# A change to a kernel

A Trainium2 kernel in raw Bass. Each change is traced through the code before it is run; then its result is given, and at the end why.

## The inputs

From the reference program:

~~~python
kernel_name = 'mk_sandwich_d2_jaxref_r8_13e0ee'
~~~

The reference program's inputs, by name, type and shape:

~~~text
L0_attn_hidden_states: float32 [4, 256, 256]
L0_attn_w_k: float32 [512, 256]
L0_attn_w_v: float32 [512, 256]
L0_attn_w_lmk: float32 [32, 256]
L0_attn_w_q_retr: float32 [32, 256]
L0_attn_w_q: float32 [2048, 256]
L0_attn_w_o: float32 [256, 2048]
L0_attn_g_chunk_norm: float32 [256]
L0_attn_g_k_norm: float32 [128]
L0_attn_g_pre_retr: float32 [256]
L0_attn_g_q_retr: float32 [32]
L0_attn_g_lmk: float32 [32]
L0_attn_g_pre: float32 [256]
L0_attn_g_q_norm: float32 [128]
L0_ffn_gate_w: float32 [32, 256]
L0_ffn_gate_b: float32 [32]
L0_ffn_w_gate: float32 [32, 256, 128]
L0_ffn_b_gate: float32 [32, 128]
L0_ffn_w_up: float32 [32, 256, 128]
L0_ffn_b_up: float32 [32, 128]
L0_ffn_w_down: float32 [32, 128, 256]
L0_ffn_b_down: float32 [32, 256]
L1_attn_W: float32 [256, 256]
L1_attn_b: float32 [256]
L1_ffn_w_gate: int8 [256, 1024]
L1_ffn_w_up: int8 [256, 1024]
L1_ffn_w_down: int8 [1024, 256]
L1_ffn_s_gate: float32 [1024]
L1_ffn_s_up: float32 [1024]
L1_ffn_s_down: float32 [256]
~~~

## The kernel

This version passes the check below. Parts that the changes do not touch are left out, as marked.

~~~python
from contextlib import ExitStack
# ... lines 2 to 7 stand in the diff
ACT = mybir.ActivationFunctionType
AX = mybir.AxisListType.X
P = 128
NT = 8
D = 256
HD = 128
H = 16
HKV = 4
# ... lines 16 to 23 stand in the diff
        self.used, self.value = False, 0
class Queue:
    def __init__(self, sem):
        self.sem, self.items = sem, []
    def __call__(self, fn, *deps):
        op = Op(self, self.sem, 1)
        self.items.append((flat(deps), fn, op))
        return op
    def dma(self, sem, fn, *deps):
        op = Op(self, sem, 16)
        op.used = True
        self.items.append((flat(deps), fn, op))
        return op
    def write(self, eng):
        seen = {}
        for deps, fn, op in self.items:
            for d in deps:
                if seen.get(id(d.sem), 0) < d.value:
                    eng.wait_ge(d.sem, d.value)
                    seen[id(d.sem)] = d.value
            ins = fn(eng)
            if op.used:
                ins.then_inc(op.sem, op.step)
# ... lines 47 to 57 left out
def number(queues):
    counts = {}
    for q in queues:
        for _, _, op in q.items:
# ... lines 62 to 68 stand in the diff
            return ctx.enter_context(nc.sbuf_tensor(name, shape, dt))
        def sem(name):
            return ctx.enter_context(nc.semaphore(name))
        pe, dve, act, pool, sp = (Queue(sem(n)) for n in ("s_pe", "s_dve", "s_act", "s_pool", "s_sp"))
        ps = [ctx.enter_context(nc.psum_tensor(f"ps{i}", [P, 512], F32)) for i in range(8)]
        free = [None] * 8
        X = sb("X", [P, NT, D])
# ... lines 76 to 93 stand in the diff
        gl_s = sb("gl_s", [32, 2])
        gw_s = sb("gw_s", [P, 2, E])
        ones = sb("ones", [P, P])
        mh = sb("mh", [P, 64])
        st = sb("st", [P, 8, NT, 6])
# ... lines 99 to 108 stand in the diff
            for s in shape:
# ... lines 110 to 116 stand in the diff
                a = a.rearrange("p (a b c) -> p a b c", b=shape[1], c=shape[2])
            return a
        ident = cs[:, 0:128]
        mask = cs[:, 128:192].rearrange("p (t c) -> p t c", c=8)
# ... lines 121 to 123 left out
        ld = {}
        def load(name, dst, src, *deps, q=sp):
            ld[name] = q.dma(sem("d_" + name), lambda e: e.dma_start(dst, src), *deps)
            return ld[name]
        hs_v = hs.rearrange("(t p) d -> p t d", p=P)
        for b in range(4):
            load(f"x{b}", X[:, 2 * b:2 * b + 2, :], hs_v[:, 2 * b:2 * b + 2, :])
            if b == 0:
                load("cst", cs[:, :], cst)
# ... lines 133 to 145 stand in the diff
            for t in range(t0, t1):
                a = dve(lambda e, t=t: e.bn_stats(st[:, n, t, :], src(t)), deps)
                a = dve(lambda e, t=t: e.bn_aggr(mv[:, n, t, :], st[:, n, t, :]), a)
            a = dve(lambda e: e.tensor_scalar(ve[:, n, t0:t1], mv[:, n, t0:t1, 1], EPS, None, ALU.add), a)
# ... lines 150 to 152 left out
        def rsqrt(dst, src, n, scale, *deps):
            a = dve(lambda e: e.tensor_scalar(src, src, scale, EPS, ALU.mult, ALU.add), deps)
            m = mh[:, 0:n]
            if len(dst.shape) == 3:
                m = m.rearrange("p (a b) -> p a b", b=dst.shape[2])
# ... lines 158 to 164 stand in the diff
        k_glq = dve(lambda e: e.tensor_scalar(glq, gl_s[:, 0:1], gl_s[:, 1:2], 32 ** -0.5, ALU.mult, ALU.mult), ld["gl"])
# ... lines 166 to 173 stand in the diff
        lqs = small(8, 64)
        lqq = small(8, 32)
        ssr, rr = small(8), small(8)
        ssq, rq = small(8, 16), small(8, 16)
        e_H, e_x1, e_sq, e_kT, e_V = [None] * 8, [None] * 8, [None] * 8, [None] * 8, [None] * 8
        e_xT, e_c = [None] * 4, [None] * 2
# ... lines 180 to 212 left out
        def pre_d(g):
            s = slice(4 * g, 4 * g + 4)
            a = rsqrt(cc[:, s], ssx[:, s], 4, 1.0 / D, e_sq[4 * g:4 * g + 4])
            a2 = dve(lambda e: e.tensor_tensor(c2[:, s], cc[:, s], cc[:, s], ALU.mult), a)
# ... lines 217 to 223 left out
        pre_d(0)
        pre_d(1)
# ... lines 226 to 243 stand in the diff
            a = dve(lambda e: e.tensor_scalar(ssk[:, t, :], ssk[:, t, :], c2[:, t:t + 1], EPS, ALU.mult, ALU.add), a, e_c[t // 4])
            k_pow[t] = pool(lambda e: e.tensor_tensor(rk[:, t, :], ssk[:, t, :], mh[:, 0:4], ALU.pow), a, k_mh)
        def k_b(t):
            kb, j = t % 4, t % 2
# ... lines 248 to 251 left out
            def trk(e):
                for h in range(4):
                    i = e.transpose(ps[kb][:, h * 128:h * 128 + 128], kh[:, j, h * 128:h * 128 + 128], ident)
                return i
# ... lines 256 to 262 stand in the diff
                k_a(t)
# ... lines 264 to 269 stand in the diff
            bank = 6 + i % 2
            sl = b % 2
            def f(e):
                for u in range(2):
                    for kt in range(2):
                        ii = e.matmul(ps[bank][:, u * 256:u * 256 + 256], lhsT=wq_s[:, kt, (2 * i + u) * 128:(2 * i + u) * 128 + 128],
# ... lines 276 to 283 stand in the diff
            bank = 6 + i % 2
            def g(e):
                for j in range(2):
                    for u in range(2):
                        ii = e.matmul(ps[bank][:, j * 2 + u:j * 2 + u + 1], lhsT=sq[:, i % 2, u * 256 + j * 128:u * 256 + j * 128 + 128],
# ... lines 289 to 299 left out
        free[7] = e_lq
# ... lines 301 to 320 left out
        free[0] = a
# ... lines 322 to 333 left out
        free[0] = k_lmT
# ... lines 335 to 344 left out
        free[0] = a
# ... lines 346 to 366 left out
        NU = len(units)
        u_S, u_P, u_T, u_F, u_O, u_Z = {}, {}, {}, {}, {}, {}
        pr_free, PT_free, oT_free = [None] * RU, [None] * 2, [None] * 2
        e_o = {}
        e_h2, e_xT2 = [None] * 8, [None] * 8
        def views(u):
            t, hd, n = units[u]
            nh, nk = len(hd), 32 * n
            return t, hd, n, nh, nk, pr[:, u % RU, 0:nh * nk]
        def s_score(u):
            t, hd, n, nh, nk, pv = views(u)
# ... lines 378 to 385 stand in the diff
                qT_free[sl] = m
            S = ps[bank][:, 0:nh * nk].rearrange("p (a s) -> p a s", s=32)
            mm = mx[:, u % RU, 0:nh * n]
            a = dve(lambda e: e.tensor_reduce(mm, S, AX, ALU.max), m)
# ... lines 390 to 395 left out
        def s_weigh(u):
            t, hd, n, nh, nk, pv = views(u)
# ... lines 398 to 404 left out
        def s_flip(u):
# ... lines 406 to 409 left out
            def f(e):
                for x, (lo, hi) in enumerate(parts):
                    for i in range(nh):
                        ii = e.transpose(ps[bank][0:hi - lo, x * 256 + i * 128:x * 256 + i * 128 + 128], pv[:, i * nk + lo:i * nk + hi], ident)
                return ii
            tp = pe(f, u_P[u], free[bank])
# ... lines 416 to 422 left out
        def s_value(u):
            t, hd, n, nh, nk, pv = views(u)
            parts, ev, w = u_T[u]
# ... lines 426 to 436 stand in the diff
        def s_out(t):
            def f(e):
                for h in range(H):
                    ii = e.matmul(ps[5][:, 0:256], lhsT=oT[:, t % 2, h, :], rhs=wo_s[:, h, :], start=h == 0, stop=h == H - 1)
                return ii
# ... lines 442 to 446 left out
        def finish(n, t, z):
            a = stats(n, t, t + 1, lambda t: Y[:, t, :], z)
            a = normal(n, t, Y[:, t, :], Y[:, t, :], dve, a)
            return pool(lambda e: e.tensor_tensor(X[:, t, :], X[:, t, :], Y[:, t, :], ALU.add), a)
        def flip(n, t, src, bank, deps, dst=None):
            def tr(e):
                for kt in range(2):
                    i = e.transpose(ps[bank][:, kt * 128:kt * 128 + 128], src[:, kt * 128:kt * 128 + 128], ident)
                return i
            tp = pe(tr, deps, free[bank])
            c = act(lambda e: e.activation(xT[:, :, t * 128:t * 128 + 128], ps[bank][:, 0:256].rearrange("p (k q) -> p k q", k=2), ACT.Copy), tp)
# ... lines 458 to 463 stand in the diff
            v = {}
            def c1():
                v["a"] = stats(1, t, t + 1, lambda t: Y[:, t, :], u_Z[t])
            def c2():
                a = normal(1, t, Y[:, t, :], Y[:, t, :], dve, v["a"])
                e_o[t] = pool(lambda e: e.tensor_tensor(X[:, t, :], X[:, t, :], Y[:, t, :], ALU.add), a)
            def c3():
# ... lines 471 to 484 stand in the diff
                s_weigh(u - 1)
            if 3 <= u < NU + 3:
# ... lines 487 to 493 left out
                if 2 <= i <= 9:
                    q_b(b, i - 2)
# ... lines 496 to 624 stand in the diff
                bank = 4 + (half * 2 + o) % 4
                h5 = slice(half * 512, half * 512 + 512)
                def f(e, o=o, bank=bank, h5=h5):
                    for kt in range(2):
                        i = e.matmul(ps[bank][:, :], lhsT=Wt_s[:, kt, o * 128:o * 128 + 128], rhs=xT[:, kt, h5], start=kt == 0, stop=kt == 1)
                    return i
                m = pe(f, ld["W"], e_xT3[4 * half:4 * half + 4], free[bank])
                s = act(lambda e, o=o, bank=bank, h5=h5: e.activation(LM[:, o, h5], ps[bank][:, :], ACT.Sigmoid, bias=cl_b[:, o:o + 1]), m, pe_attn)
                free[bank] = s
                a = dve(lambda e, o=o, h5=h5: e.tensor_tensor(U[:, o, h5], LM[:, o, h5], xT[:, o, h5], ALU.mult), s)
# ... lines 635 to 665 stand in the diff
            h5 = slice(half * 512, half * 512 + 512)
            e_f = []
            for i8_ in range(8):
                gb, ub = i8_ % 2, 2 + i8_ % 2
                buf = i8_ % 2
                def mmf(bank, off, h5=h5):
                    def f(e):
                        for kt in range(2):
                            i = e.matmul(ps[bank][:, :], lhsT=wg4[:, kt, off:off + 128], rhs=xT[:, kt, h5], start=kt == 0, stop=kt == 1)
                        return i
                    return f
                mg = pe(mmf(gb, i8_ * 128), k_w4, e_xT4[4 * half:4 * half + 4], free[gb])
# ... lines 678 to 684 left out
            for j in range(4):
                t = 4 * half + j
                bank = 4 + j
                def f(e, j=j, bank=bank):
                    for i8_ in range(8):
                        i = e.matmul(ps[bank][:, 0:256], lhsT=FU[:, i8_, j * 128:j * 128 + 128], rhs=wd4[:, i8_, :], start=i8_ == 0, stop=i8_ == 7)
                    return i
# ... lines 692 to 696 left out
                outs.append(sp.dma(sem(f"d_o{t}"), lambda e, t=t: e.dma_start(out[t * 128:t * 128 + 128, :], X[:, t, :]), a))
# ... lines 698 to 704 left out
        def _(eng):
            pool.write(eng)
        @block.scalar
        def _(eng):
            act.write(eng)
        @block.vector
        def _(eng):
            dve.write(eng)
        @block.tensor
        def _(eng):
# ... lines 715 to 721 stand in the diff
    k = np.arange(8)[None, None, :]
    ok = (t % 2) * 128 + p >= (k + 1) * 32
    c[:, 128:192] = ok.reshape(128, 64)
    c[:, 192:256] = np.where(ok, 0.0, -1e30).reshape(128, 64)
    c[:, 256:264] = (~ok.any(-1)).reshape(128, 8)
    ind = np.zeros((128, 8, 32), np.float32)
    for tt in range(8):
# ... lines 729 to 734 stand in the diff
    def kt(w):
        return w.reshape(w.shape[0], 2, 128).transpose(2, 1, 0)
    def col(v):
        return v.reshape(-1, 128).T
    a = {}
    a["hs"] = x["L0_attn_hidden_states"].reshape(1024, 256)
    a["wA"] = kt(np.concatenate([x["L0_attn_w_q"], x["L0_attn_w_k"], x["L0_attn_w_v"], x["L0_attn_w_lmk"], x["L0_attn_w_q_retr"]], 0))
# ... lines 742 to 758 stand in the diff
    a["w8d"] = np.ascontiguousarray(x["L1_ffn_w_down"].reshape(8, 128, 256).transpose(1, 0, 2)).view(np.int32)
    a["cst"] = constants()
    return {k: np.ascontiguousarray(v) for k, v in a.items()}
def kernel(**inputs):
# ... lines 763 to 768 left out
    for name, a in layout({k: _np.asarray(v) for k, v in inputs.items()}).items():
        arrays[f"in_{name}"] = a
        args.append(nc.dram_tensor(f"in_{name}", a.shape, _mybir.dt.from_np(a.dtype), kind="ExternalInput").ap())
    args.append(nc.dram_tensor("out_0", (1024, 256), _mybir.dt.float32, kind="ExternalOutput").ap())
# ... lines 773 to 775 left out
~~~

## The check

Each version is built for the chip and then run in the instruction-level simulator with its race detector on. The run must end, and the outputs must be finite and agree with the reference within bounds. A version can fail by a data race, a semaphore race, a deadlock, NaN or inf, wrong values, a read of memory that it has not written, or a refusal by the build. The simulator fills memory that was never written with NaN and refuses most reads of bytes that still belong to an earlier tile.

## Change 1, to the kernel above

~~~diff
--- before.py
+++ after.py
@@ -2,6 +2,8 @@
 import concourse.bass as bass
 from concourse import mybir
 F32 = mybir.dt.float32
+BF16 = mybir.dt.bfloat16
+F16 = mybir.dt.float16
 I8 = mybir.dt.int8
 I32 = mybir.dt.int32
 ALU = mybir.AluOpType
@@ -16,8 +18,8 @@
 G = H // HKV
 E = 32
 INTER = 1024
+TILES = 63
 EPS = 1e-5
-NEXP = 2
 class Op:
     def __init__(self, queue, sem, step):
         self.queue, self.sem, self.step = queue, sem, step
@@ -62,7 +64,7 @@
             if op.used:
                 counts[id(op.sem)] = counts.get(id(op.sem), 0) + op.step
                 op.value = counts[id(op.sem)]
-def program(nc, hs, wA, woT, cols, gpre, sdown, gateb, gl, gwT, wgu, wdn, bdn, WT, w8gu, w8d, cst, out):
+def program(nc, hs, wA, woT, cols, gpre, sdown, gateb, gl, gwT, wex, b3, WT, w8gu, w8d, cst, out):
     ctx = ExitStack()
     with ctx:
         def sb(name, shape, dt=F32):
@@ -76,18 +78,21 @@
         Hh = sb("Hh", [P, NT, D])
         Y = sb("Y", [P, NT, D])
         xT = sb("xT", [P, 2, 1024])
-        wq_s = sb("wq_s", [P, 2, 3136])
+        W = sb("W", [P, E * 768])
+        wkv_s = W[:, 0:2176].rearrange("p (k n) -> p k n", k=2)
+        wq_s = W[:, 8192:12288].rearrange("p (k n) -> p k n", k=2)
+        qT1 = sb("qT1", [P, 4096])
+        qT = [W[:, 12288:16384].rearrange("p (h t) -> p h t", h=H), qT1[:, :].rearrange("p (h t) -> p h t", h=H)]
+        kT = [W[:, 16384 + 2048 * b:16384 + 2048 * b + 1024].rearrange("p (h t) -> p h t", h=HKV) for b in range(4)]
+        V = [W[:, 16384 + 2048 * (t // 2) + 1024 + 512 * (t % 2):16384 + 2048 * (t // 2) + 1536 + 512 * (t % 2)] for t in range(8)]
         wo_s = sb("wo_s", [P, H, D])
-        kT = sb("kT", [P, HKV, 1024])
-        V = sb("V", [P, NT, 512])
-        qT = sb("qT", [P, 2, H, 256])
         sq = sb("sq", [P, 2, 512])
         kh = sb("kh", [P, 2, 512])
-        pr = sb("pr", [P, 5, 448])
-        PT = sb("PT", [P, 2, 512])
+        pr = W[:, 5888:8128].rearrange("p (a n) -> p a n", a=5)
+        PT = W[:, 4864:5888].rearrange("p (a n) -> p a n", a=2)
         oT = sb("oT", [P, 2, H, P])
-        cs = sb("cs", [P, 128 + 64 + 64 + 8 + 256])
-        cl = sb("cl", [P, 90])
+        cs = sb("cs", [P, 889])
+        cl = sb("cl", [P, 24])
         gpre_s = sb("gpre_s", [P, D])
         sdn_s = sb("sdn_s", [P, D])
         gb_s = sb("gb_s", [P, E])
@@ -99,10 +104,9 @@
         mv = sb("mv", [P, 8, NT, 2])
         ve = sb("ve", [P, 8, NT])
         rs = sb("rs", [P, 8, NT])
-        sm = sb("sm", [P, 2560])
-        ewt = sb("ewt", [P, NEXP, 768])
-        mo = oT[:, :, :, :].rearrange("p a h q -> p (a h q)")[:, 0:3072].rearrange("p (a b n) -> p a b n", a=2, b=3)
-        bd_s = sb("bd_s", [E, D])
+        sm = sb("sm", [P, 3072])
+        b3f = sq[0:96, 1, :]
+        b3s = sb("b3s", [96, 512], BF16)
         at = [0]
         def small(*shape):
             n = 1
@@ -110,7 +114,7 @@
                 n *= s
             a = sm[:, at[0]:at[0] + n]
             at[0] += n
-            assert at[0] <= 2560
+            assert at[0] <= 3072
             if len(shape) == 2:
                 a = a.rearrange("p (a b) -> p a b", b=shape[1])
             if len(shape) == 3:
@@ -133,13 +137,15 @@
                 load("cols", cl[:, :], cols)
                 load("gpre", gpre_s[:, :], gpre.partition_broadcast(P))
                 load("gl", gl_s[:, :], gl)
-                load("wkv", wq_s[:, :, 2048:3136], wA[:, :, 2048:3136])
-        load("wq", wq_s[:, :, 0:2048], wA[:, :, 0:2048])
+                load("wkv", wkv_s, wA[:, :, 2048:3136])
+        load("wq", wq_s, wA[:, :, 0:2048])
         load("wo", wo_s[:, :, :], woT)
         load("sdn", sdn_s[:, :], sdown.partition_broadcast(P))
         load("gb", gb_s[:, :], gateb.partition_broadcast(P))
         load("gw", gw_s[:, :, :], gwT)
-        load("bd", bd_s[:, :], bdn)
+        def weights(name, e0, e1, *deps):
+            load(name, W[:, e0 * 768:e1 * 768], wex[:, e0 * 768:e1 * 768], *deps)
+        weights("e1", 3, 6)
         k_ones = pool(lambda e: e.memset(ones[:, :], 1.0))
         k_mh = pool(lambda e: e.memset(mh[:, :], -0.5))
         def stats(n, t0, t1, src, *deps):
@@ -158,7 +164,6 @@
             return pool(lambda e: e.tensor_tensor(dst, src, m[0:dst.shape[0]], ALU.pow), a, k_mh)
         cl_gc, cl_gr, cl_gk, cl_gq = cl[:, 0:2], cl[:, 2:4], cl[:, 4:5], cl[:, 5:6]
         cl_b, cl_sg, cl_su = cl[:, 6:8], cl[:, 8:16], cl[:, 16:24]
-        cl_bg, cl_bu = cl[:, 24:56], cl[:, 56:88]
         gqk = small(1)
         glq = small(1)[0:32]
         k_gqk = dve(lambda e: e.tensor_scalar(gqk, cl_gk, cl_gq, HD ** -0.5, ALU.mult, ALU.mult), ld["cols"])
@@ -166,8 +171,8 @@
         k_w = None
         for kt in range(2):
             k_w = [k_w,
-                   dve(lambda e, kt=kt: e.tensor_scalar(wq_s[:, kt, 2048:3104], wq_s[:, kt, 2048:3104], cl_gc[:, kt:kt + 1], None, ALU.mult), ld["wkv"], ld["cols"]),
-                   dve(lambda e, kt=kt: e.tensor_scalar(wq_s[:, kt, 3104:3136], wq_s[:, kt, 3104:3136], cl_gr[:, kt:kt + 1], None, ALU.mult), ld["wkv"], ld["cols"])]
+                   dve(lambda e, kt=kt: e.tensor_scalar(wkv_s[:, kt, 0:1056], wkv_s[:, kt, 0:1056], cl_gc[:, kt:kt + 1], None, ALU.mult), ld["wkv"], ld["cols"]),
+                   dve(lambda e, kt=kt: e.tensor_scalar(wkv_s[:, kt, 1056:1088], wkv_s[:, kt, 1056:1088], cl_gr[:, kt:kt + 1], None, ALU.mult), ld["wkv"], ld["cols"])]
         r1, r1t = small(8), small(8)
         ssx, cc, c2 = small(8), small(8), small(8)
         ssk, rk = small(8, 4), small(8, 4)
@@ -226,18 +231,18 @@
         def proj(t, bank, at_, lo, n):
             def f(e):
                 for kt in range(2):
-                    i = e.matmul(ps[bank][:, at_:at_ + n], lhsT=xT[:, kt, t * 128:t * 128 + 128], rhs=wq_s[:, kt, lo:lo + n], start=kt == 0, stop=kt == 1)
+                    i = e.matmul(ps[bank][:, at_:at_ + n], lhsT=xT[:, kt, t * 128:t * 128 + 128], rhs=wkv_s[:, kt, lo:lo + n], start=kt == 0, stop=kt == 1)
                 return i
             return f
         k_pow, k_sq, k_mm = [None] * 8, [None] * 8, [None] * 8
         def k_a(t):
             kb, vb, j = t % 4, 4 + t % 2, t % 2
-            mk = pe(proj(t, kb, 0, 2048, 512), e_xT[t // 2], k_w, free[kb])
-            mvv = pe(proj(t, vb, 0, 2560, 512), free[vb])
-            k_mm[t] = pe(proj(t, 7, t * 64, 3072, 64))
+            mk = pe(proj(t, kb, 0, 0, 512), e_xT[t // 2], k_w, free[kb])
+            mvv = pe(proj(t, vb, 0, 512, 512), free[vb])
+            k_mm[t] = pe(proj(t, 7, t * 64, 1024, 64))
             s = act(lambda e: e.activation(sq[:, j, :], ps[kb][:, :], ACT.Square), mk, sq_free[j], e_sq[6:8])
             k_sq[t] = s
-            e_V[t] = act(lambda e: e.activation(V[:, t, :], ps[vb][:, :], ACT.Copy, scale=cc[:, t:t + 1]), mvv, e_c[t // 4])
+            e_V[t] = act(lambda e: e.activation(V[t], ps[vb][:, :], ACT.Copy, scale=cc[:, t:t + 1]), mvv, e_c[t // 4])
             free[vb] = e_V[t]
             a = dve(lambda e: e.tensor_reduce(ssk[:, t, :], sq[:, j, :].rearrange("p (h d) -> p h d", d=128), AX, ALU.add), s)
             sq_free[j] = a
@@ -256,7 +261,7 @@
             tp = pe(trk, a)
             kh_free[j] = tp
             e_kT[t] = dve(lambda e: e.tensor_scalar(
-                kT[:, :, t * 128:t * 128 + 128], ps[kb][:, :].rearrange("p (h k) -> p h k", k=128), gqk, None, ALU.mult), tp, k_gqk)
+                kT[t // 2][:, :, (t % 2) * 128:(t % 2) * 128 + 128], ps[kb][:, :].rearrange("p (h k) -> p h k", k=128), gqk, None, ALU.mult), tp, k_gqk)
             free[kb] = e_kT[t]
         for t in range(10):
             if t < 8:
@@ -264,6 +269,7 @@
             if t >= 2:
                 k_b(t - 2)
         e_q, q_ss = {}, {}
+        pe_q = [None]
         qT_free = [None, None]
         qd = {}
         def q_a(b, i):
@@ -276,8 +282,9 @@
                                       rhs=xT[:, kt, b * 256:b * 256 + 256], start=kt == 0, stop=kt == 1)
                 return ii
             m = pe(f, e_xT[b], ld["wq"], free[bank])
+            pe_q[0] = m
             s = act(lambda e: e.activation(sq[:, i % 2, :], ps[bank][:, :], ACT.Square), m, sq_free[i % 2])
-            e_q[b, i] = dve(lambda e: e.tensor_copy(qT[:, sl, 2 * i:2 * i + 2, :], ps[bank][:, :].rearrange("p (h t) -> p h t", h=2)), s, qT_free[sl])
+            e_q[b, i] = dve(lambda e: e.tensor_copy(qT[sl][:, 2 * i:2 * i + 2, :], ps[bank][:, :].rearrange("p (h t) -> p h t", h=2)), s, qT_free[sl])
             free[bank] = e_q[b, i]
             q_ss[b, i] = s
         def q_b(b, i):
@@ -378,8 +385,8 @@
             b, bank, sl, j = t // 2, u % 2, (t // 2) % 2, t % 2
             def f(e):
                 for i, h in enumerate(hd):
-                    ii = e.matmul(ps[bank][:, i * nk:i * nk + nk], lhsT=qT[:, sl, h, j * 128:j * 128 + 128],
-                                  rhs=kT[:, h // G, b * 256:b * 256 + nk], start=True, stop=True)
+                    ii = e.matmul(ps[bank][:, i * nk:i * nk + nk], lhsT=qT[sl][:, h, j * 128:j * 128 + 128],
+                                  rhs=kT[b][:, h // G, 0:nk], start=True, stop=True)
                 return ii
             m = pe(f, [e_q[b, h // 2] for h in hd], e_kT[2 * b], e_kT[2 * b + 1], free[bank])
             if hd[-1] == H - 1 and j == 1:
@@ -426,11 +433,12 @@
             kv = hd[0] // G
             def g(e):
                 for x, (lo, hi) in enumerate(parts):
-                    ii = e.matmul(ps[4][:, 0:w], lhsT=V[0:hi - lo, 2 * (t // 2) + x, kv * 128:kv * 128 + 128],
+                    ii = e.matmul(ps[4][:, 0:w], lhsT=V[2 * (t // 2) + x][0:hi - lo, kv * 128:kv * 128 + 128],
                                   rhs=PT[0:hi - lo, u % 2, x * 256:x * 256 + w], start=x == 0, stop=x == len(parts) - 1)
                 return ii
             m = pe(g, ev, e_V[t - t % 2], e_V[t], free[4])
             PT_free[u % 2] = m
+            v_last[t // 2] = m
             c = act(lambda e: e.activation(oT[:, t % 2, hd[0]:hd[0] + nh, :], ps[4][:, 0:w].rearrange("p (h q) -> p h q", q=128), ACT.Copy), m, oT_free[t % 2])
             free[4] = c
             u_O[t] = c
@@ -458,6 +466,10 @@
             free[bank] = c
             return c
         plan = {}
+        h2d = nc.dram_tensor("h2_rows", (1024, 256), F32, kind="Internal").ap()
+        yd = nc.dram_tensor("y_rows", (TILES * 128, 256), F32, kind="Internal").ap()
+        LG, M8, M8i = small(8, 32), small(8, 8), sb("M8i", [P, NT, 8], mybir.dt.uint32)
+        h2_out, e_m8, e_i8 = [], [None] * 8, [None] * 8
         def at_step(u, fn):
             plan.setdefault(u, []).append(fn)
         def chain(t, u):
@@ -471,14 +483,35 @@
                 v["b"] = stats(2, t, t + 1, lambda t: X[:, t, :], e_o[t])
             def c4():
                 e_h2[t] = normal(2, t, Hh[:, t, :], X[:, t, :], dve, v["b"])
-            for k, fn in enumerate((c1, c2, c3, c4)):
+            def c5():
+                h2_out.append(sp.dma(sem(f"d_h{t}"), lambda e: e.dma_start(h2d[t * 128:t * 128 + 128, :], Hh[:, t, :]), e_h2[t]))
+                e_xT2[t] = flip(2, t, Hh[:, t, :], 5, e_h2[t])
+            def c6():
+                def lg(e):
+                    for kt in range(2):
+                        i = e.matmul(ps[5][:, 0:32], lhsT=xT[:, kt, t * 128:t * 128 + 128], rhs=gw_s[:, kt, :], start=kt == 0, stop=kt == 1)
+                    return i
+                a = pe(lg, e_xT2[t], ld["gw"], free[5])
+                a = dve(lambda e: e.tensor_tensor(LG[:, t, :], ps[5][:, 0:32], gb_s[:, :], ALU.add), a, ld["gb"])
+                free[5] = a
+                a = dve(lambda e: e.max(M8[:, t, :], LG[:, t, :]), a)
+                e_m8[t] = a
+                e_i8[t] = dve(lambda e: e.max_index(M8i[:, t, :], M8[:, t, :], LG[:, t, :]), a)
+            for k, fn in enumerate((c1, c2, c3, c4, c5, c6)):
                 at_step(u + k, fn)
         for b in range(4):
             at_step(12 * b + 8, lambda t=2 * b: s_out(t))
             chain(2 * b, 12 * b + 9)
             at_step(12 * b + 16, lambda t=2 * b + 1: s_out(t))
             chain(2 * b + 1, 12 * b + 17)
-        for u in range(NU + 9):
+        def w_q():
+            weights("e0", 0, 3, k_mm, e_V, e_kT)
+            weights("e2", 10, 16, [pe_q[0]])
+        at_step(45, w_q)
+        at_step(50, lambda: weights("e3", 16, 21, [v_last[2]]))
+        at_step(50, lambda: weights("e4", 21, 29, [v_last[2]]))
+        v_last = {}
+        for u in range(NU + 14):
             if u < NU:
                 s_score(u)
             if 1 <= u <= NU:
@@ -496,129 +529,214 @@
             for fn in plan.get(u, []):
                 fn()
         pe_attn = pe.items[-1][2]
-        for t in range(8):
-            e_xT2[t] = flip(2, t, Hh[:, t, :], t % 2, e_h2[t])
-        def lg(e):
-            for t in range(8):
-                for kt in range(2):
-                    i = e.matmul(ps[7][:, t * 32:t * 32 + 32], lhsT=xT[:, kt, t * 128:t * 128 + 128], rhs=gw_s[:, kt, :], start=kt == 0, stop=kt == 1)
+        load("b3", b3f, b3, pe_attn)
+        weights("e5", 29, 32, pe_attn)
+        weights("e6", 6, 10, pe_attn)
+        iota128, iota32 = cs[:, 520:648], cs[:, 648:744]
+        tok1, tri, pcol, thr = cs[:, 744:752], cs[:, 752:880], cs[:, 880:881], cs[:, 881:889]
+        idxf, wgt, wsum = small(8, 4), small(8, 4), small(8)
+        ohf = qT1[:, 1536:2560]
+        OH = ohf.rearrange("p (t k x) -> p t k x", t=8, k=4)
+        t3 = qT1[:, 0:1024].rearrange("p (t k x) -> p t k x", t=8, k=4)
+        Mb = kh[:, 0, 0:128].bitcast(BF16)
+        trib = kh[:, 0, 128:256].bitcast(BF16)
+        oneb, tric = trib[:, 128:256], trib[:, 0:128]
+        iob = kh[:, 0, 256:320].bitcast(BF16)
+        LO = Y[:, :, :].rearrange("p t d -> p (t d)").bitcast(F16).rearrange("p (g n) -> p g n", n=128)
+        TI = xT[:, 0, :].bitcast(F16).rearrange("p (g n) -> p g n", n=64)
+        k_tri = dve(lambda e: e.tensor_copy(tric, tri), pe_attn)
+        k_tri = [k_tri, dve(lambda e: e.tensor_copy(oneb, ones[:, :])), dve(lambda e: e.tensor_copy(iob, iota128))]
+        bh = sq[0:96, 0, :]
+        a = dve(lambda e: e.tensor_copy(b3s[:, :], b3f), ld["b3"], pe_attn)
+        a = dve(lambda e: e.tensor_tensor(bh, b3f, b3s[:, :], ALU.subtract), a)
+        a32 = dve(lambda e: e.tensor_copy(b3s[32:64, :], bh[32:64, :]), a)
+        a = dve(lambda e: e.tensor_copy(b3s[64:96, :], bh[64:96, :]), a)
+        a = dve(lambda e: e.tensor_tensor(bh[64:96, :], bh[64:96, :], b3s[64:96, :], ALU.subtract), a)
+        k_b3 = [a32, dve(lambda e: e.tensor_copy(b3s[64:96, :], bh[64:96, :]), a)]
+        k_ix = dve(lambda e: e.tensor_copy(idxf, M8i[:, :, 0:4]), e_i8)
+        k_oh = dve(lambda e: e.tensor_tensor(OH.rearrange("p t k x -> p (t k) x"), iota32[:, 0:32].unsqueeze(1).to_broadcast([P, 32, 32]),
+                                             idxf.rearrange("p t k -> p (t k)").unsqueeze(2).to_broadcast([P, 32, 32]), ALU.is_equal), k_ix, pe_attn)
+        m1, m2 = lqq, lqs[:, :, 0:32]
+        a = dve(lambda e: e.tensor_tensor(m1, OH[:, :, 0, :], OH[:, :, 1, :], ALU.add), k_oh)
+        c = dve(lambda e: e.tensor_tensor(m2, OH[:, :, 2, :], OH[:, :, 3, :], ALU.add), k_oh)
+        k_m = dve(lambda e: e.tensor_tensor(Mb.rearrange("p (t x) -> p t x", x=32), m1, m2, ALU.add), a, c)
+        mr = pe(lambda e: e.matmul(ps[0][:, 0:256], lhsT=tric, rhs=Mb, start=True, stop=True), k_m, k_tri, free[0])
+        mt = pe(lambda e: e.matmul(ps[1][:, 0:256], lhsT=oneb, rhs=Mb, start=True, stop=True), free[1])
+        B = small(9, 32)
+        a = dve(lambda e: e.tensor_copy(B[:, 1, :], ps[1][:, 0:32]), mt)
+        z0 = dve(lambda e: e.memset(B[:, 0, :], 0.0))
+        for t in range(1, 8):
+            a = dve(lambda e, t=t: e.tensor_tensor(B[:, t + 1, :], B[:, t, :], ps[1][:, t * 32:t * 32 + 32], ALU.add), a)
+        free[1] = a
+        k_B = a
+        n8 = t3.rearrange("p t k x -> p (t k x)")[:, 0:256].rearrange("p (x j) -> p x j", j=8)
+        nt, I, sb_ = small(32), small(32), small(32)
+        a = dve(lambda e: e.tensor_tensor(n8, B[:, 8, :].unsqueeze(2).to_broadcast([P, 32, 8]), thr.unsqueeze(1).to_broadcast([P, 32, 8]), ALU.is_gt), a, pe_attn)
+        a = dve(lambda e: e.tensor_reduce(nt, n8, AX, ALU.add), a)
+        k_I = dve(lambda e: e.tensor_tensor_scan(I, ones[:, 0:32], nt, 0.0, ALU.mult, ALU.add), a, k_ones)
+        k_s = dve(lambda e: e.tensor_tensor(sb_, I, nt, ALU.subtract), k_I)
+        R = lqs[:, :, 32:64]
+        a = dve(lambda e: e.tensor_tensor(R, ps[0][:, 0:256].rearrange("p (t x) -> p t x", x=32), B[:, 0:8, :], ALU.add), mr, k_B, z0)
+        free[0] = a
+        a = dve(lambda e: e.scalar_tensor_tensor(out=R, in0=sb_.unsqueeze(1).to_broadcast([P, 8, 32]), scalar=128.0, in1=R, op0=ALU.mult, op1=ALU.add), a, k_s)
+        for k in range(4):
+            x = dve(lambda e, k=k: e.tensor_tensor(t3[:, :, k, :], OH[:, :, k, :], R, ALU.mult), a)
+        pos = small(8, 4)
+        k_pos = dve(lambda e: e.tensor_reduce(pos.rearrange("p t k -> p (t k)"), t3.rearrange("p t k x -> p (t k) x"), AX, ALU.add), x)
+        posi = sb("posi", [P, 32], I32)
+        hi_i, lo_i = sb("hi_i", [P, 32], I32), sb("lo_i", [P, 32], I32)
+        hi_f, lo_f = small(32), small(32)
+        k_posi = dve(lambda e: e.tensor_copy(posi[:, :], pos.rearrange("p t k -> p (t k)")), k_pos)
+        a = dve(lambda e: e.tensor_scalar(hi_i[:, :], posi[:, :], 7, None, ALU.logical_shift_right), k_posi)
+        c = dve(lambda e: e.tensor_scalar(lo_i[:, :], posi[:, :], 127, None, ALU.bitwise_and), k_posi)
+        a = dve(lambda e: e.tensor_copy(hi_f, hi_i[:, :]), a)
+        c = dve(lambda e: e.tensor_copy(lo_f, lo_i[:, :]), c)
+        for g in range(32):
+            x = dve(lambda e, g=g: e.tensor_scalar(LO[:, g, :], iob, lo_f[:, g:g + 1], None, ALU.is_equal), c, list(e_o.values()))
+        for g in range(32):
+            y = dve(lambda e, g=g: e.tensor_scalar(TI[:, g, :], iob[:, 0:64], hi_f[:, g:g + 1], tok1[:, g // 4:g // 4 + 1], ALU.is_equal, ALU.mult), a, e_i8)
+        def inv(e):
+            for g in range(32):
+                i = e.matmul(ps[0][:, 0:64], lhsT=LO[:, g, :], rhs=TI[:, g, :], start=g == 0, stop=g == 31)
             return i
-        a = pe(lg, e_xT2, ld["gw"], free[7])
-        LG = small(8, 32)
-        M8, M8i = small(8, 8), sb("M8i", [P, NT, 8], mybir.dt.uint32)
-        idxf = small(8, 4)
-        wgt, wsum = small(8, 4), small(8)
-        iot = sb("iot", [P, E])
-        k_iot = pool(lambda e: e.iota(iot[:, :], [[1, E]], 0, 0, allow_small_or_imprecise_dtypes=True))
-        WTK = small(8, 32)
-        oh = small(8, 32)
-        k_lg = dve(lambda e: e.tensor_tensor(LG, ps[7][:, 0:256].rearrange("p (t x) -> p t x", x=32), gb_s[:, :].unsqueeze(1).to_broadcast([P, 8, 32]), ALU.add), a, ld["gb"])
-        free[7] = k_lg
-        for t in range(8):
-            a = dve(lambda e, t=t: e.max(M8[:, t, :], LG[:, t, :]), k_lg)
-            i8 = dve(lambda e, t=t: e.max_index(M8i[:, t, :], M8[:, t, :], LG[:, t, :]), a)
-        k_ix = dve(lambda e: e.tensor_copy(idxf, M8i[:, :, 0:4]), i8)
-        a = dve(lambda e: e.tensor_tensor(wgt, M8[:, :, 0:4], M8[:, :, 0:1].to_broadcast([P, 8, 4]), ALU.subtract), a)
+        a = pe(inv, x, y, free[0])
+        tk, tki = small(64), sb("tki", [P, 64], I32)
+        a = dve(lambda e: e.tensor_scalar(tk, ps[0][:, 0:64], -1.0, 0.0, ALU.add, ALU.max), a)
+        free[0] = a
+        k_tok = dve(lambda e: e.tensor_copy(tki[:, :], tk), a)
+        cmp, te, tsel = small(32)[0:64], small(1)[0:64], small(97)[0:64]
+        a = dve(lambda e: e.tensor_scalar(cmp, I[0:64, :], pcol[0:64], None, ALU.is_le), k_I)
+        a = dve(lambda e: e.tensor_reduce(te, cmp, AX, ALU.add), a)
+        a = dve(lambda e: e.tensor_scalar(te, te, 31.0, None, ALU.min), a)
+        a1 = dve(lambda e: e.tensor_scalar(tsel[:, 0:96], iota32[0:64, :], te, None, ALU.is_equal), a)
+        a2 = dve(lambda e: e.tensor_scalar(tsel[:, 96:97], te, 768.0, None, ALU.mult), a)
+        a = pe(lambda e: e.transpose(ps[1][0:97, 0:64], tsel, ident[0:64, 0:64]), a1, a2, free[1])
+        selb = sb("selb", [96, 64], BF16)
+        offi = sb("offi", [97, 64], I32)
+        k_sel = dve(lambda e: e.tensor_copy(selb[:, :], ps[1][0:96, 0:64]), a)
+        k_off = dve(lambda e: e.tensor_copy(offi[96:97, :], ps[1][96:97, 0:64]), a)
+        free[1] = [k_sel, k_off]
+        a = dve(lambda e: e.tensor_tensor(wgt, M8[:, :, 0:4], M8[:, :, 0:1].to_broadcast([P, 8, 4]), ALU.subtract), e_m8)
         a = act(lambda e: e.activation(wgt, wgt, ACT.Exp), a)
         a = dve(lambda e: e.tensor_reduce(wsum, wgt, AX, ALU.add), a)
         a = dve(lambda e: e.reciprocal(wsum, wsum), a)
         k_wg = dve(lambda e: e.tensor_tensor(wgt, wgt, wsum.unsqueeze(2).to_broadcast([P, 8, 4]), ALU.mult), a)
-        a = k_wg
-        for k in range(4):
-            o = WTK if k == 0 else oh
-            a = dve(lambda e, k=k, o=o: e.tensor_tensor(o, iot[:, :].unsqueeze(1).to_broadcast([P, 8, 32]), idxf[:, :, k:k + 1].to_broadcast([P, 8, 32]), ALU.is_equal), a, k_ix, k_iot)
-            a = dve(lambda e, k=k, o=o: e.tensor_tensor(o, o, wgt[:, :, k:k + 1].to_broadcast([P, 8, 32]), ALU.mult), a)
-            if k:
-                a = dve(lambda e: e.tensor_tensor(WTK, WTK, oh, ALU.add), a)
-        k_wtk = a
-        WTT = sq[0:E, :, :].rearrange("p a n -> p (a n)")
-        for g in range(2):
-            def trw(e, g=g):
-                for i4 in range(4):
-                    i = e.transpose(ps[6][0:32, i4 * 128:i4 * 128 + 128], WTK[:, 4 * g + i4, :], ident)
+        mb = oT[:, :, :, :].rearrange("p a h q -> p (a h q)")
+        NX, NY = 4, 3
+        xg = [mb[:, 256 * i:256 * i + 256] for i in range(NX)]
+        xt = [mb[:, 1024 + 256 * i:1280 + 256 * i] for i in range(2)]
+        eg = [mb[:, 1536 + 512 * i:2048 + 512 * i] for i in range(2)]
+        ht = [mb[:, 2560 + 128 * i:2688 + 128 * i] for i in range(2)]
+        yb = [mb[:, 2816 + 256 * i:3072 + 256 * i] for i in range(NY)]
+        xg_free, xt_free, eg_free, ht_free, yb_free = [None] * NX, [None] * 2, [None] * 2, [None] * 2, [None] * NY
+        g_sem = [sem(f"d_g{i}") for i in range(NX)]
+        y_sem = [sem(f"d_y{i}") for i in range(NY)]
+        m_x, m_xt, m_h, m_ht = {}, {}, {}, {}
+        regs = {}
+        y_out = []
+        wall = [ld[f"e{i}"] for i in range(7)]
+        def gather(j):
+            m_x[j] = pool.dma(g_sem[j % NX], lambda e: e.indirect_dma_start(
+                xg[j % NX], None, h2d, bass.IndirectOffsetOnAxis(ap=tki[:, j:j + 1], axis=0)), k_tok, h2_out, xg_free[j % NX], pe_attn)
+        def m_flip(j):
+            bank = j % 2
+            def f(e):
+                for kt in range(2):
+                    i = e.transpose(ps[bank][:, kt * 128:kt * 128 + 128], xg[j % NX][:, kt * 128:kt * 128 + 128], ident)
                 return i
-            a = pe(trw, k_wtk, free[6])
-            k_wtt = act(lambda e, g=g: e.activation(WTT[:, g * 512:g * 512 + 512], ps[6][0:32, :], ACT.Copy), a)
-            free[6] = k_wtt
-        bu1 = small(32)
-        k_bu = dve(lambda e: e.tensor_scalar(bu1, cl_bu, 1.0, None, ALU.add), ld["cols"])
-        ew_free = [None] * NEXP
-        e_moe = []
-        it = 0
-        mo_free = [pe_attn, pe_attn]
-        seln = kT[0:E, :, :].rearrange("p a n -> p (a n)").rearrange("p (x n) -> p x n", x=E)
-        k_sel = pool(lambda e: e.memset(seln[:, :, :], 0.0), pe_attn)
-        k_sel = pool(lambda e: e.affine_select(out=seln[:, :, :], in_=seln[:, :, :], pattern=[[-1, E], [0, P]], compare_op=ALU.not_equal, fill=1.0, base=0, channel_multiplier=1), k_sel)
-        for half in range(2):
-            acc = [ps[0], ps[1]]
-            t0 = 4 * half
-            def bias(e, half=half):
-                for j in range(4):
-                    i = e.matmul(ps[j // 2][:, (j % 2) * 256:(j % 2) * 256 + 256], lhsT=WTT[:, half * 512 + j * 128:half * 512 + j * 128 + 128], rhs=bd_s[:, :],
-                                 start=j % 2 == 0, stop=False, skip_group_check=True)
+            a = pe(f, m_x[j], free[bank])
+            xg_free[j % NX] = a
+            m_xt[j] = dve(lambda e: e.tensor_copy(xt[j % 2], ps[bank][:, 0:256]), a, xt_free[j % 2])
+            free[bank] = m_xt[j]
+        def m_up(j):
+            bank = 2 + j % 2
+            def f(e):
+                if j % 8 == 0:
+                    n = min(8, TILES - j)
+                    _, r = nc.values_load_multi_w_load_instructions(
+                        offi[96:97, j:j + n], engines=[mybir.EngineType.PE], min_val=0, max_val=31 * 768,
+                        skip_runtime_bounds_check_because="the table was clamped to the last expert")
+                    for k in range(n):
+                        regs[j + k] = r[k]
+                e.matmul(ps[bank][:, 0:256], lhsT=selb[:, j:j + 1].to_broadcast([96, 128]), rhs=b3s[:, 0:256], start=True, stop=False)
+                for kt in range(2):
+                    i = e.matmul(ps[bank][:, 0:256], lhsT=xt[j % 2][:, kt * 128:kt * 128 + 128], rhs=W[:, bass.ds(regs[j] + kt * 256, 256)],
+                                 start=False, stop=kt == 1)
                 return i
-            pe(bias, k_wtt, ld["bd"], free[0], free[1])
-            pend = None
-            def down(e_, buf, sl, half=half):
-                def f(e):
-                    for j in range(4):
-                        i = e.matmul(ps[j // 2][:, (j % 2) * 256:(j % 2) * 256 + 256], lhsT=mo[:, buf, 2, j * 128:j * 128 + 128], rhs=ewt[:, sl, 512:768],
-                                     start=False, stop=e_ == E - 1, skip_group_check=True)
-                    return i
-                return f
-            for x in range(E):
-                sl = it % NEXP
-                buf = it % 2
-                dl = sp.dma(sem(f"d_e{sl}") if it < NEXP else ld[f"e{sl}"].sem, lambda e, x=x, sl=sl: e.dma_start(ewt[:, sl, 0:512], wgu[x]), ew_free[sl])
-                d2 = sp.dma(dl.sem, lambda e, x=x, sl=sl: e.dma_start(ewt[:, sl, 512:768], wdn[x]))
-                ld[f"e{sl}"] = dl
-                gb, ub, wb = 2 + it % 2, 4 + it % 2, 6 + it % 2
-                def mmf(bank, off, sl=sl, half=half):
-                    def f(e):
-                        for kt in range(2):
-                            i = e.matmul(ps[bank][:, :], lhsT=ewt[:, sl, kt * 256 + off:kt * 256 + off + 128], rhs=xT[:, kt, half * 512:half * 512 + 512], start=kt == 0, stop=kt == 1)
-                        return i
-                    return f
-                mg = pe(mmf(gb, 0), d2, e_xT2, free[gb])
-                mu = pe(mmf(ub, 128), free[ub])
-                mw = pe(lambda e, x=x, wb=wb, half=half: e.matmul(ps[wb][:, :], lhsT=seln[:, x, :], rhs=WTT[:, half * 512:half * 512 + 512], start=True, stop=True), k_sel, k_wtt, free[wb])
-                if pend:
-                    md = pe(*pend[:2])
-                    ew_free[pend[2]] = md
-                    mo_free[pend[3]] = md
-                a1 = dve(lambda e, x=x, gb=gb, buf=buf: e.tensor_scalar(mo[:, buf, 0, :], ps[gb][:, :], cl_bg[:, x:x + 1], 7.0, ALU.add, ALU.min), mg, mo_free[buf])
-                free[gb] = a1
-                a2 = act(lambda e, buf=buf: e.activation(mo[:, buf, 2, :], mo[:, buf, 0, :], ACT.Sigmoid, scale=1.702), a1)
-                a3 = dve(lambda e, x=x, ub=ub, buf=buf: e.tensor_scalar(mo[:, buf, 1, :], ps[ub][:, :], bu1[:, x:x + 1], -6.0, ALU.add, ALU.max), mu, k_bu)
-                free[ub] = a3
-                a4 = dve(lambda e, buf=buf: e.scalar_tensor_tensor(out=mo[:, buf, 1, :], in0=mo[:, buf, 1, :], scalar=8.0, in1=mo[:, buf, 0, :], op0=ALU.min, op1=ALU.mult), a3, a1)
-                a5 = pool(lambda e, buf=buf: e.tensor_tensor(mo[:, buf, 1, :], mo[:, buf, 1, :], mo[:, buf, 2, :], ALU.mult), a4, a2)
-                a6 = dve(lambda e, wb=wb, buf=buf: e.tensor_tensor(mo[:, buf, 2, :], mo[:, buf, 1, :], ps[wb][:, :], ALU.mult), a5, mw)
-                free[wb] = a6
-                pend = (down(x, buf, sl), [a6], sl, buf)
-                it += 1
-            md = pe(*pend[:2])
-            ew_free[pend[2]] = md
-            mo_free[pend[3]] = md
-            for j in range(4):
-                z = act(lambda e, j=j, t=t0 + j: e.activation(Y[:, t, :], ps[j // 2][:, (j % 2) * 256:(j % 2) * 256 + 256], ACT.Copy), md)
-                free[j // 2] = z
-                e_moe.append(finish(3, t0 + j, z))
-        Wt_s = wq_s[:, :, 0:256]
+            a = pe(f, m_xt[j], k_off, k_sel, k_b3, wall, free[bank])
+            xt_free[j % 2] = a
+            g = eg[j % 2]
+            a1 = dve(lambda e: e.tensor_scalar(g[:, 0:128], ps[bank][:, 0:128], 7.0, None, ALU.min), a, eg_free[j % 2])
+            s = act(lambda e: e.activation(g[:, 256:384], g[:, 0:128], ACT.Sigmoid, scale=1.702), a1)
+            a2 = dve(lambda e: e.tensor_scalar(g[:, 128:256], ps[bank][:, 128:256], -7.0, 7.0, ALU.max, ALU.min), a1)
+            free[bank] = a2
+            a2 = dve(lambda e: e.scalar_tensor_tensor(out=g[:, 128:256], in0=g[:, 128:256], scalar=1.0, in1=g[:, 0:128], op0=ALU.add, op1=ALU.mult), a2)
+            m_h[j] = dve(lambda e: e.tensor_tensor(g[:, 384:512], g[:, 128:256], g[:, 256:384], ALU.mult), a2, s)
+        def m_turn(j):
+            bank = 4 + j % 2
+            a = pe(lambda e: e.transpose(ps[bank][:, 0:128], eg[j % 2][:, 384:512], ident), m_h[j], free[bank])
+            eg_free[j % 2] = a
+            m_ht[j] = act(lambda e: e.activation(ht[j % 2], ps[bank][:, 0:128], ACT.Copy), a, ht_free[j % 2])
+            free[bank] = m_ht[j]
+        def m_down(j):
+            bank = 6 + j % 2
+            def f(e):
+                e.matmul(ps[bank][:, 0:256], lhsT=selb[:, j:j + 1].to_broadcast([96, 128]), rhs=b3s[:, 256:512], start=True, stop=False)
+                return e.matmul(ps[bank][:, 0:256], lhsT=ht[j % 2], rhs=W[:, bass.ds(regs[j] + 512, 256)], start=False, stop=True)
+            a = pe(f, m_ht[j], free[bank])
+            ht_free[j % 2] = a
+            c = act(lambda e: e.activation(yb[j % NY], ps[bank][:, 0:256], ACT.Copy), a, yb_free[j % NY])
+            free[bank] = c
+            yb_free[j % NY] = sp.dma(y_sem[j % NY], lambda e: e.dma_start(yd[j * 128:j * 128 + 128, :], yb[j % NY]), c)
+            y_out.append(yb_free[j % NY])
+        for j in range(NX - 1):
+            gather(j)
+        for j in range(TILES + 3):
+            if j + NX - 1 < TILES:
+                if j:
+                    gather(j + NX - 2)
+            if j == TILES - NX + 1:
+                gather(TILES - 1)
+            if j < TILES:
+                m_flip(j)
+            if 1 <= j <= TILES:
+                m_up(j - 1)
+            if 2 <= j <= TILES + 1:
+                m_turn(j - 2)
+            if 3 <= j:
+                m_down(j - 3)
+        pe_moe = pe.items[-1][2]
+        e_moe = [None] * 8
+        yg = [W[:, 1024 * i:1024 * i + 1024].rearrange("p (k d) -> p k d", k=4) for i in range(8)]
+        c_sem = [sem(f"d_c{i}") for i in range(8)]
+        m_c = {}
+        for t in range(8):
+            for k in range(4):
+                m_c[t] = pool.dma(c_sem[t], lambda e, t=t, k=k: e.indirect_dma_start(
+                    yg[t][:, k, :], None, yd, bass.IndirectOffsetOnAxis(ap=posi[:, 4 * t + k:4 * t + k + 1], axis=0)),
+                    y_out[-NY:], pe_moe, k_posi)
+        for t in range(8):
+            z = dve(lambda e, t=t: e.tensor_scalar(Y[:, t, :], yg[t][:, 0, :], wgt[:, t, 0:1], None, ALU.mult), m_c[t], k_wg)
+            for k in range(1, 4):
+                z = dve(lambda e, t=t, k=k: e.scalar_tensor_tensor(out=Y[:, t, :], in0=yg[t][:, k, :], scalar=wgt[:, t, k:k + 1], in1=Y[:, t, :],
+                                                                   op0=ALU.mult, op1=ALU.add), z)
+            e_moe[t] = finish(3, t, z)
+        Wt_s = qT1[:, 1024:1536].rearrange("p (k n) -> p k n", k=2)
         load("W", Wt_s, WT, pe_attn)
-        w8i = sb("w8", [P, 2, 512], I32)
-        w8 = w8i[:, :, :].bitcast(I8)
-        w8di = sb("w8dn", [P, 8, 64], I32)
-        w8dn = w8di[:, :, :].bitcast(I8)
-        load("w8", w8i[:, :, :], w8gu)
-        load("w8d", w8di[:, :, :], w8d)
+        w8i = qT1[:, 2560:3584].bitcast(I32).rearrange("p (k n) -> p k n", k=2)
+        w8 = qT1[:, 2560:3584].bitcast(I8).rearrange("p (k n) -> p k n", k=2)
+        w8di = qT1[:, 3584:4096].bitcast(I32).rearrange("p (i n) -> p i n", n=64)
+        w8dn = qT1[:, 3584:4096].bitcast(I8).rearrange("p (i n) -> p i n", n=256)
+        load("w8", w8i, w8gu, pe_attn)
+        load("w8d", w8di, w8d, pe_attn)
         e_xT3 = []
         for t in range(8):
             a = stats(4, t, t + 1, lambda t: X[:, t, :], e_moe[t])
             a = normal(4, t, Hh[:, t, :], X[:, t, :], dve, a)
-            e_xT3.append(flip(4, t, Hh[:, t, :], 2 + t % 2, [a, md]))
-        LM = V[:, 0:4, :].rearrange("p t x -> p (t x)").rearrange("p (k t) -> p k t", k=2)
-        U = V[:, 4:8, :].rearrange("p t x -> p (t x)").rearrange("p (k t) -> p k t", k=2)
+            e_xT3.append(flip(4, t, Hh[:, t, :], 2 + t % 2, [a, pe_moe]))
+        LM = W[:, 8192:10240].rearrange("p (k t) -> p k t", k=2)
+        U = W[:, 10240:12288].rearrange("p (k t) -> p k t", k=2)
+        SC = W[:, 12288:14336].rearrange("p (k t) -> p k t", k=2)
         e_s = []
         for half in range(2):
             for o in range(2):
@@ -635,31 +753,30 @@
                 a = dve(lambda e, o=o, h5=h5: e.tensor_tensor(U[:, o, h5], xT[:, o, h5], U[:, o, h5], ALU.subtract), a)
                 for j in range(2):
                     b5 = slice(half * 512 + j * 256, half * 512 + j * 256 + 256)
-                    z = dve(lambda e, o=o, b5=b5: e.tensor_tensor_scan(kT[:, o, b5], LM[:, o, b5], U[:, o, b5], 0.0, ALU.mult, ALU.add), a)
+                    z = dve(lambda e, o=o, b5=b5: e.tensor_tensor_scan(SC[:, o, b5], LM[:, o, b5], U[:, o, b5], 0.0, ALU.mult, ALU.add), a)
                 e_s.append(z)
         e_l3, e_xT4 = [], []
         for t in range(8):
             bank = t % 4
             def tr(e, t=t, bank=bank):
                 for kt in range(2):
-                    i = e.transpose(ps[bank][:, kt * 128:kt * 128 + 128], kT[:, kt, t * 128:t * 128 + 128], ident)
+                    i = e.transpose(ps[bank][:, kt * 128:kt * 128 + 128], SC[:, kt, t * 128:t * 128 + 128], ident)
                 return i
             tp = pe(tr, e_s[2 * (t // 4):2 * (t // 4) + 2], free[bank])
             z = act(lambda e, t=t, bank=bank: e.activation(Y[:, t, :], ps[bank][:, 0:256], ACT.Copy), tp)
             free[bank] = z
             e_l3.append(finish(5, t, z))
-        wf = qT[:, :, :, :].rearrange("p a h t -> p (a h t)")
-        wg4 = wf[:, 0:4096].rearrange("p (k n) -> p k n", k=2)
-        wd4 = wf[:, 4096:6144].rearrange("p (i n) -> p i n", n=256)
-        k_w4 = [pool(lambda e, k=k: e.tensor_copy(wg4[:, k, :], w8[:, k, :]), ld["w8"], pe_attn) for k in range(2)]
-        k_w4d = pool(lambda e: e.tensor_copy(wd4, w8dn[:, :, :]), ld["w8d"], pe_attn)
+        wg4 = W[:, 14336:18432].rearrange("p (k n) -> p k n", k=2)
+        wd4 = W[:, 18432:20480].rearrange("p (i n) -> p i n", n=256)
+        k_w4 = [pool(lambda e, k=k: e.tensor_copy(wg4[:, k, :], w8[:, k, :]), ld["w8"], pe_moe) for k in range(2)]
+        k_w4d = pool(lambda e: e.tensor_copy(wd4, w8dn), ld["w8d"], pe_moe)
         for t in range(8):
             a = stats(6, t, t + 1, lambda t: X[:, t, :], e_l3[t])
             a = normal(6, t, Hh[:, t, :], X[:, t, :], dve, a)
             e_xT4.append(flip(6, t, Hh[:, t, :], 4 + t % 2, [a, e_s]))
-        FU = wq_s[:, :, :].rearrange("p k n -> p (k n)")[:, 512:512 + 4096].rearrange("p (i n) -> p i n", n=512)
+        FU = W[:, 20480:24576].rearrange("p (i n) -> p i n", n=512)
         fu_free = [None, None]
-        sl4 = kh
+        sl4 = sq
         outs = []
         fin_free = None
         for half in range(2):
@@ -715,7 +832,7 @@
             pe.write(eng)
 def constants():
     import numpy as np
-    c = np.zeros((P, 520), np.float32)
+    c = np.zeros((P, 889), np.float32)
     c[:, 0:128] = np.eye(128)
     p = np.arange(128)[:, None, None]
     t = np.arange(8)[None, :, None]
@@ -729,6 +846,12 @@
         for pp in range(128):
             ind[pp, tt, tt * 4 + pp // 32] = 1.0 / 32
     c[:, 264:520] = ind.reshape(128, 256)
+    c[:, 520:648] = np.arange(128)
+    c[:, 648:744] = np.arange(96) % 32
+    c[:, 744:752] = np.arange(8) * 128 + np.arange(128)[:, None] + 1
+    c[:, 752:880] = np.arange(128)[:, None] < np.arange(128)[None, :]
+    c[:, 880] = np.arange(128)
+    c[:, 881:889] = np.arange(8) * 128
     return c
 def layout(x):
     import numpy as np
@@ -742,17 +865,17 @@
     a["woT"] = x["L0_attn_w_o"].reshape(256, 16, 128).transpose(2, 1, 0)
     a["cols"] = np.concatenate([
         col(x["L0_attn_g_chunk_norm"]), col(x["L0_attn_g_pre_retr"]), col(x["L0_attn_g_k_norm"]), col(x["L0_attn_g_q_norm"]),
-        col(x["L1_attn_b"]), col(x["L1_ffn_s_gate"]), col(x["L1_ffn_s_up"]), x["L0_ffn_b_gate"].T, x["L0_ffn_b_up"].T,
-        np.zeros((128, 2), np.float32)], 1)
+        col(x["L1_attn_b"]), col(x["L1_ffn_s_gate"]), col(x["L1_ffn_s_up"])], 1)
     a["gpre"] = x["L0_attn_g_pre"]
     a["sdown"] = x["L1_ffn_s_down"]
     a["gateb"] = x["L0_ffn_gate_b"]
     a["gl"] = np.stack([x["L0_attn_g_q_retr"], x["L0_attn_g_lmk"]], 1)
     a["gwT"] = kt(x["L0_ffn_gate_w"])
     gu = np.concatenate([x["L0_ffn_w_gate"], x["L0_ffn_w_up"]], 2)
-    a["wgu"] = gu.reshape(32, 2, 128, 256).transpose(0, 2, 1, 3).reshape(32, 128, 512)
-    a["wdn"] = x["L0_ffn_w_down"]
-    a["bdn"] = x["L0_ffn_b_down"]
+    gu = gu.reshape(32, 2, 128, 256).transpose(2, 0, 1, 3).reshape(128, 32, 512)
+    a["wex"] = np.concatenate([gu, x["L0_ffn_w_down"].transpose(1, 0, 2)], 2).reshape(128, 32 * 768)
+    b = np.concatenate([x["L0_ffn_b_gate"], x["L0_ffn_b_up"], x["L0_ffn_b_down"]], 1)
+    a["b3"] = np.tile(b, (3, 1))
     a["WT"] = kt(x["L1_attn_W"])
     g8 = np.concatenate([x["L1_ffn_w_gate"], x["L1_ffn_w_up"]], 1)
     a["w8gu"] = np.ascontiguousarray(g8.reshape(2, 128, 2048).transpose(1, 0, 2)).view(np.int32)
~~~

### Trace

1. Hunks in diff order.
- Constants: BF16, F16 and `TILES = 63` arrive, `NEXP` goes, and `program` takes `wex, b3`.
- Buffers: one `W` of `[P, E * 768]` = 24576 floats now holds `wkv_s`, `wq_s`, half of `qT`, `kT`, `V`, `pr` and `PT`. `qT1` is new. `cs` is 889 wide, `cl` 24, `sm` 3072. `b3f` sits on `sq`.
- Loads: `wkv` and `wq` move, and `weights()` loads expert ranges into `W`, the first being `e1`.
- `proj`, `k_a`, `k_b`, `q_a`, `s_score`, `s_value`: re-indexing, plus `pe_q` and `v_last`.
- Chain steps c5 and c6: `h2d` stores, `flip` and router logits on bank 5, `max` and `max_index`.
- Plan: `w_q` at step 45, `e3` and `e4` at step 50, then `e5`, `e6`, `b3` after `pe_attn`.
- MoE: routing by one-hot, prefix counts, inverse table, 63 tiles with gathers, and a combine by gathers.
- Tail: `LM`, `U`, `SC`, `wg4`, `wd4`, `FU` in `W`; `w8`, `w8d`, `Wt_s` in `qT1`.
- Host: constants and the `wex`, `b3` layouts.

2. Map of `W` in columns. `wkv_s` 0:2176. `PT` 4864:5888. `pr` 5888:8128, five slots of 448, so slot 4 is 7680:8128. `wq_s` 8192:12288. `qT[0]` 12288:16384. `kT`/`V` block b starts at 16384 + 2048·b and the last ends at 24576. These attention ranges do not overlap one another.

3. Expert loads at 768 columns each: e0 0:2304, e1 2304:4608, e6 4608:7680, e2 7680:12288, e3 12288:16128, e4 16128:22272, e5 22272:24576. Together they cover `W` once. Each must wait for the last use of whatever attention data it overlaps.

4. e1 has no dependence. Its range 2304:4608 lies between `wkv_s` (to 2176) and `PT` (from 4864), so nothing is hit.

5. e0 overlaps `wkv_s`. It waits on `k_mm, e_V, e_kT`. The third matmul of each `k_a` is `k_mm[t]`, and the Trainium skill (TensorE page) says matmuls complete in program order, so every `proj` read is finished.

6. e3 overlaps `qT[0]`, whose last block is b = 2. It waits on `v_last[2]`, a PE operation issued after block 2's scores. e4 reaches 22272, inside block 2's `kT`/`V` (20480:22528) and below block 3's start at 22528. `v_last[2]` is the last value matmul of block 2. `v_last = {}` is assigned before the loop runs the lambdas. Both close.

7. e5 and e6 wait on `pe_attn`, the last PE operation of attention. `PT` and `pr` slots 0 to 3 are read by PE in `s_value` and `s_flip`, so those ranges are free by then.

8. e2: does 7680:12288 contain only `wq_s`? The line is `weights("e2", 10, 16, [pe_q[0]])`. Columns 7680:8128 belong to slot 4 of `pr`. The only listed wait is for the last query projection, `pe_q[0] = m`. That covers `wq_s` and says nothing of `pr`.

9. Is slot 4 still live then? `views` returns `pr[:, u % RU, 0:nh * nk]`. The value of `RU` is in lines left out; `pr` has five slots both before and after, which fits RU = 5. With the plan spaced `12 * b`, four blocks give NU = 48 units. Units 4, 9, ..., 39, 44 then use slot 4. Unit 44 is scored at step 44, weighed at step 45 through `s_weigh(u - 1)`, and read by `s_flip`'s transposes `pv[:, i * nk + lo:i * nk + hi]` before its value matmul, which the loop reaches about step 47.

10. Could something earlier on the SP queue delay e2 past unit 44? At step 45 the plan first runs `chain(5, 41)`'s c5, which issues the d_h5 store waiting on `e_h2[5]`; then e0, then e2. `e_h2[5]` comes from c4 at step 44, after tile 5's `s_out` at step 40. Neither waits for unit 44's flip or weigh. The waits of e0 name much older operations. `pe_q[0]` at that point is block 3's last projection, which must precede block 3's scores, 36 and up. So e2 may issue after step 44's normalisation while unit 44's probabilities are being made or transposed.

11. By hand: SP sees s_pe past the block 3 projection and `e_h2[5]` done, and issues the DMA of 4608 columns. Unit 44's `pv` occupies 7680:8128 (an odd tile with seven landmarks and two heads: 448 columns). Its ACT and Pool writers and its PE reader have no semaphore edge to the DMA, in either direction. The write of e2 and `s_flip(44)`'s read are unordered. Worse, a late write of probabilities would also corrupt expert 10's first columns. Finding: a race on `W[:, 7680:8128]`, provided slot 4 is used.

12. The remaining space question: `W` 98304, X/Hh/Y 24576, `xT` 8192, `qT1` 16384, `wo_s` 16384, `sq` and `kh` 8192, `oT` 16384, `sm` 12288, `cs` 3556, `gpre_s` and `sdn_s` 2048, and about 6.1 KB of small ones, near 212430 bytes. The limit is about 208 KiB. It fits on printed lines, and any `sb` in unprinted lines cannot be counted.

13. Routing: 4096 assignments over 32 experts need at most 32 + 31 = 63 tiles, matching `TILES`. Token ids up to 1024 are exact in fp16. `TI` overlays `xT[:, 0]` and waits on `e_i8`, which follows each tile's logits matmul. `LO` overlays `Y` and waits on `e_o`, the last reader. Both hold.

14. Tile buffers in `mb`: xg 0:1024, xt 1024:1536, eg 1536:2560, ht 2560:2816, yb 2816:3584, all within 4096. Per-slot DMA semaphores `g_sem` and `y_sem` reissue only after the prior transfer has completed, as `xg_free` and `yb_free` require. `y_out[-NY:]` covers the latest value of all three `y_sem`, so every row of `yd` has landed before the combine gathers.

15. `offi` is written only on partition 96 and read only there, after `k_off`. `b3s` is filled in three 32-partition parts, each before `k_b3`. The `yg` gathers overwrite 0:8192 only after `pe_moe`. `w8`, `w8d` and `Wt_s` in `qT1` avoid `ohf` (1536:2560) and `t3` (0:1024).

16. Weighing: one place stands out. The e2 load was ordered against `wq_s` alone, yet its first 448 columns are the fifth `pr` slot, live until unit 44 is flipped. The race detector should report it, ahead of any value comparison. The reservation is the unprinted `RU`; with four slots in rotation the overlap would be harmless. The forecast is a data race.

Verdict before the run: it fails with a data race (chance of passing: 17 in 100).

### Result

The version failed with a data race.

~~~text
RaceCondition: Single-core race (core 0)
WRITE(W) without proper synchronization with prior op WRITE(W) which is Activation instruction #296, but this WRITE is only synchronized with Activation instructions through #292. The current op is SDMA packets on HWDGE queue of SP (qSPDynamicHW) engines 0,1,2,3,4,5,6,7,8,9,10,11,12,13,14,15 (#22 on engine 0).
Prior Instruction I-1457 : ACT Activation wait:S[s_dve]>=446 out=[dt.float32@W_set+7680:[[24576, 128], [1, 224]]] in=[dt.float32@W_set+7680:[[24576, 128], [1, 224]], 0, dt.float32@sm_set+1138:[[3072, 128], [1, 1]], 0] func=ActivationFunctionType.Exp 
Current Instruction I-97 :  SP DMACopy wait:S[s_pe]>=205 out=[dt.float32@W_set+7680:[[24576, 128], [1, 4608]]] in=[dt.float32@in_wex_set+7680:[[24576, 128], [1, 4608]]] queue=qSPDynamicHW mode=Copy oob_is_err=True cce_op=AluOpType.bypass single_packet=False ant_dge_precooked=True  update:S[d_e2]+=16
~~~

## Trying a fix

Steps 8 to 11 found it. The current DMA, I-97 on `d_e2`, waits only for `s_pe` 205 and writes 4608 columns from `W` column 7680; prior ACT #296, an Exp of 224 columns there, is later than the covered #292. Expert 10 must wait for `pe_attn`.

~~~diff
--- before.py
+++ after.py
@@ -507,5 +507,5 @@
         def w_q():
             weights("e0", 0, 3, k_mm, e_V, e_kT)
-            weights("e2", 10, 16, [pe_q[0]])
+            weights("e2", 11, 16, [pe_q[0]])
         at_step(45, w_q)
         at_step(50, lambda: weights("e3", 16, 21, [v_last[2]]))
@@ -532,5 +532,5 @@
         load("b3", b3f, b3, pe_attn)
         weights("e5", 29, 32, pe_attn)
-        weights("e6", 6, 10, pe_attn)
+        weights("e6", 6, 11, pe_attn)
         iota128, iota32 = cs[:, 520:648], cs[:, 648:744]
         tok1, tri, pcol, thr = cs[:, 744:752], cs[:, 752:880], cs[:, 880:881], cs[:, 881:889]
~~~

e2 now covers 8448:12288, wholly inside `wq_s`, so the last query projection frees it. e6 covers 4608:8448: `PT`, all of `pr` and the first 256 columns of `wq_s`, each read by PE before `pe_attn`. The seven loads still cover `W` once, and no space or semaphore is added. The remaining risk is a fault that the race hid in the unexecuted expert code, such as the registers held by `regs`, or an unprinted reader. Chance of passing: 71 in 100.

The patched version passed the check.

The pass confirms that expert 10 under `pe_attn` and e2 from column 8448 close the race, and bears out no single hunk alone; no chip ran it. This cures the fault. It gives up expert 10's early load, and with it the overlap with the last attention units. "Expert 10 must wait for `pe_attn`" is too strong: a wait on the last PE read of `pr` slot 4 would also do. "waits only for `s_pe` 205" holds for that instruction alone, since its queue had made earlier waits. That PE reads all of `pr` before `pe_attn` rests partly on left-out lines.

## Why change 1 failed

A write by a DMA over bytes that an engine other than the one issuing it still uses needs a semaphore wait, direct or through a chain, that covers the last use of all those bytes. The Trainium skill (The Big Picture page) says that the engines run in parallel and synchronize only through semaphores. Before the change `pr` was a buffer of its own, which no load wrote. A chip would be exposed too; the damage there was not run.

The trace in hindsight. Steps 8 to 11 decided the case and hold. The race bears out that slot 4 is in use, which settles the doubt about `RU` in steps 9 and 16 as far as this slot goes.

Step 11 put `s_flip(44)`'s read first and the probability write second; the detector reported the write. The 448 columns that it gives unit 44 rest on left-out lines. The reported access is 224 = 32·7 wide, which fits one of two heads with seven landmarks, but the message names no unit. NU = 48 and the unit numbers also rest on left-out lines.

Step 15 has a detail wrong that decides nothing: `b3s` is first copied on all 96 partitions, then 32:64 and 64:96 are rewritten, and `k_b3` holds the last rewrite of each. The patched version's pass showed no second fault behind the race.

To carry over. When separate buffers are folded into one arena and a load is cut at fixed block sizes, compare each load's first and last column with every view it crosses, and require a wait that covers the last user of each, not only of the main one.
